# A change to a kernel

A Trainium2 kernel in raw Bass. Each change is traced through the code before it is run; then its result is given, and at the end why.

## The inputs

From the reference program:

~~~python
kernel_name = 'mk_vit_tower_cls_d1_tok_img512_r4_650008'
~~~

The reference program's inputs, by name, type and shape:

~~~text
x: float32 [64, 3, 224, 224]
cls_tok: float32 [1, 1, 128]
L0_tok_W_main: float32 [64, 768]
L0_tok_b_main: float32 [64]
L0_tok_W_sx: float32 [16, 768]
L0_tok_b_sx: float32 [16]
L0_tok_W_sy: float32 [16, 768]
L0_tok_b_sy: float32 [16]
L0_tok_ln_g: float32 [128]
L0_tok_ln_b: float32 [128]
L0_attn_w_qkv: float32 [384, 128]
L0_attn_w_proj: float32 [128, 128]
L0_attn_b_proj: float32 [128]
L0_ffn_router_w: float32 [64, 128]
L0_ffn_bias: float32 [64]
L0_ffn_shared_w_gate: float32 [2, 64, 128]
L0_ffn_shared_w_up: float32 [2, 64, 128]
L0_ffn_shared_w_down: float32 [2, 128, 64]
L0_ffn_w_gate: float32 [64, 64, 128]
L0_ffn_w_up: float32 [64, 64, 128]
L0_ffn_w_down: float32 [64, 128, 64]
~~~

## The kernel

This version passes the check below. Parts that the changes do not touch are left out, as marked.

~~~python
from contextlib import ExitStack
import concourse.bass as bass
from concourse import mybir
F32 = mybir.dt.float32
F32R = mybir.dt.float32r
BF16 = mybir.dt.bfloat16
ALU = mybir.AluOpType
ACT = mybir.ActivationFunctionType
AX_X = mybir.AxisListType.X
D = 128
HEADS, HD = 8, 16
PS, HP = 16, 8
GRID = 14
NTOK = 1 + GRID * GRID
PAIR = 2 * NTOK
COLS = PAIR + 2
T = 99
START = [0, T, NTOK, NTOK + T]
WIDTH = [T, NTOK - T, T, NTOK - T]
EXPERTS, TOPK, F = 64, 6, 64
ROUTED = EXPERTS // 2
UNITS = ROUTED + 1
EPS = 1e-5
GATE_EPS = 1e-9
LOWEST = -104.0
FILLER = -1e30
CHOSEN = 1.0
CREDITS_Y = 2
ROUTE_STEPS = 13
CONV_AT = {22: 1, 23: 2, 25: 1, 26: 2, 27: 1, 28: 1}
def vit_layer(nc, x, conv_w, conv_b, masks, perm, ident, cls_tok, ln_g, ln_b, w_qk, w_v, w_p, b_proj,
              w_r, b_r, w_gate, w_up, w_down, select, before, out):
    B = x.shape[0]
    PAIRS = B // 2
    CAPACITY = float(max(1, int(B * NTOK * TOPK * 2.0 / EXPERTS)))
    with ExitStack() as ctx:
        def sb(name, shape, dt=F32):
            return ctx.enter_context(nc.sbuf_tensor(name, shape, dt))
        def sem(name):
            return ctx.enter_context(nc.semaphore(name))
        def sems(name, n):
            return [sem(f"{name}{i}") for i in range(n)]
        gate_ps = ctx.enter_context(nc.psum_tensor("gate_ps", [128, 512], F32))
        up_ps = ctx.enter_context(nc.psum_tensor("up_ps", [128, 512], F32))
        share_ps = ctx.enter_context(nc.psum_tensor("share_ps", [128, 512], F32))
        y_ps = ctx.enter_context(nc.psum_tensor("y_ps", [128, 512], F32))
        A = ctx.enter_context(nc.psum_tensor("A", [128, 4, 512], F32))
        SCORES = A[0:T, 0:2, 0:PAIR].rearrange("p a (h k) -> p a h k", h=2)
# ... lines 49 to 67 left out
        up_lo = sb("up_lo", [128, UNITS, 128], F32R)
        down_sb = sb("down_sb", [128, UNITS, 128])
        stage = down_sb[:].rearrange("p u m -> p (u m)")
        select_sb = sb("select_sb", [128, ROUTED, 128], F32R)
        image = sb("image", [96, 2 * GRID, GRID * PS])
        raw = sb("raw", [128, COLS])
        pad_y = sb("pad_y", [128, 2, 16, 16])
        pad_x = sb("pad_x", [128, 2, 16, 16])
        bn = sb("bn", [T, 3, 4, 6])
# ... lines 77 to 80 left out
        xn = sb("xn", [T, 4, 128])
        xT1 = sb("xT1", [128, COLS])
        q_sb = sb("q_sb", [128, 2, COLS])
        k_sb = sb("k_sb", [128, 2, 4, PAIR])
        v_sb = sb("v_sb", [T, 4, HEADS, 32])
        negmax = sb("negmax", [T, 8, 4])
        sums = sb("sums", [T, 4, HEADS])
# ... lines 88 to 90 left out
        prob = sb("prob", [T, 4, NTOK + 1])
        probT = sb("probT", [T, 2, 2, 4, T])
        heads = sb("heads", [128, 2, COLS])
# ... lines 94 to 96 left out
        xT2 = sb("xT2", [128, COLS])
# ... lines 98 to 108 left out
        slot = logit
        kept = marked[:, :, 0:EXPERTS]
        counts = sb("counts", [T, EXPERTS])
        share_tok = sb("share_tok", [T, 4, 128], F32R)
        share_sb = sb("share_sb", [128, PAIR], F32R)
        x_hi = sb("x_hi", [128, PAIR], F32R)
        x_lo = sb("x_lo", [128, PAIR], F32R)
        tanh = sb("tanh", [128, 2, PAIR])
        hidden = sb("hidden", [128, 3, PAIR])
# ... lines 118 to 120 left out
        stage_in = sem("stage_in")
        split_step = sem("split_step")
        presets = sem("presets")
        image_in = sem("image_in")
        conv_done = sem("conv_done")
        conv_read = sem("conv_read")
# ... lines 127 to 132 left out
        rstd_ready = sems("rstd_ready", 3)
# ... lines 134 to 137 left out
        h0_biased = sem("h0_biased")
# ... lines 139 to 142 left out
        qk_ready = sems("qk_ready", 4)
        v_done = sem("v_done")
        v_ready = sem("v_ready")
# ... lines 146 to 148 left out
        pt_done = [sems("pt_done_a", 8), sems("pt_done_b", 8)]
        pt_ready = [sems("pt_ready_a", 8), sems("pt_ready_b", 8)]
        pv_done = sems("pv_done", 8)
        pv_read = sems("pv_read", 8)
# ... lines 153 to 168 left out
        share_hi = sem("share_hi")
        share_tok_ready = sem("share_tok_ready")
# ... lines 171 to 176 left out
        up_done = sem("up_done")
        share_done = sem("share_done")
        tanh_done = sem("tanh_done")
        silu_done = sem("silu_done")
        gated_done = sem("gated_done")
        hidden_done = sem("hidden_done")
        y_done = sem("y_done")
        y_read = sem("y_read")
# ... lines 185 to 188 left out
        NCONST = 17
        x_view = x.rearrange("(p b) c (t y) x -> p c y b t x", b=2, y=PS)
        out_view = out.rearrange("(p b) t d -> p t b d", b=2)
        IMAGE = 12 * 16
        STORED = 2 * 16
        def combo(c):
            return c // 4, c // 2 % 2, c % 2
        def hold(eng, sem_, value):
            eng.wait_ge(sem_, value)
            eng.nop(nofuse=True)
        block = ctx.enter_context(nc.Block())
        @block.sync
        def _(sp):
            for dst, src in ((conv_sb[:], conv_w.rearrange("p (a b) -> p a b", a=HP)),
                             (conv_bias[:], conv_b), (mask_sb[:], masks), (perm_sb[:], perm),
                             (id_sb[:], ident), (cls_sb[:], cls_tok),
                             (wqk_sb[:], w_qk.rearrange("p (a b) -> p a b", a=4)), (wv_sb[:], w_v),
                             (wp_sb[:], w_p.rearrange("p (a b) -> p a b", a=2)), (wr_sb[:], w_r),
                             (before_f, before.rearrange("p (a b) -> p a b", a=2))):
                sp.dma_start(dst, src).then_inc(consts_in, 16)
            def load_image(p):
                for g in range(2):
                    w = GRID * PS - HP * g
                    for c in range(3):
                        for b in range(2):
                            sp.dma_start(image[48 * g + 16 * c:48 * g + 16 * c + 16, GRID * b:GRID * (b + 1), 0:w],
                                         x_view[p, c, :, b, :, HP * g:HP * g + w]).then_inc(image_in, 16)
            load_image(0)
            for dst, src in ((lng_sb, ln_g), (lnb_sb, ln_b), (bproj_sb, b_proj), (brout_sb, b_r)):
                sp.dma_start(dst[:], src).then_inc(consts_in, 16)
            sp.dma_start(stage, w_gate).then_inc(stage_in, 16)
            sp.wait_ge(split_step, 2)
            sp.dma_start(stage, w_up).then_inc(stage_in, 16)
            sp.wait_ge(split_step, 4)
            sp.dma_start(stage[:, 0:ROUTED * 128], select).then_inc(stage_in, 16)
            sp.wait_ge(split_step, 5)
            sp.dma_start(stage, w_down).then_inc(weights_in, 16)
            sp.wait_ge(conv_done, 1)
            load_image(1)
            def store(p):
                sp.wait_ge(out_added, p + 1 + CREDITS_Y)
                for half in range(2):
                    w = WIDTH[half]
                    sp.dma_start(out_view[p, T * half:T * half + w],
                                 out_sb[0:w].rearrange("t (b h) d -> t h b d", h=2)[:, half]
                                 ).then_inc(out_stored, 16)
                sp.wait_ge(out_stored, STORED * (p + 1))
                sp.sem_inc(out_free, 1)
            with sp.Fori(0, PAIRS - 2) as p:
                sp.wait_ge(conv_done, p + 2)
                load_image(p + 2)
                store(p)
            store(PAIRS - 2)
            store(PAIRS - 1)
        @block.tensor
        def _(pe):
            mm, tr = nc.tensor.matmul, nc.tensor.transpose
            ident_t = id_sb[0:T, 0:T]
            def conv(lo, hi):
                for px in range(lo, hi):
                    last = mm(A[:, 0, 0:2 * GRID * GRID].rearrange("p (t x) -> p t x", x=GRID),
                              conv_sb[:, px, :],
                              image[:].rearrange("p t (x q) -> p t x q", q=PS)[:, :, :, px],
                              start=(px == 0), stop=(px == HP - 1))
                return last
            def tokens_to_features(dst, src):
                for j in range(4):
                    w = WIDTH[j]
                    last = tr(dst[:, START[j]:START[j] + w], src[0:w, j, :], id_sb[0:w, 0:w])
                return last
            def scores(c):
                b, g, half = combo(c)
                j = 2 * b + half
                for r in range(4):
                    last = mm(SCORES[:, r // 2, r % 2], q_sb[:, g, START[j]:START[j] + T],
                              k_sb[:, g, r, NTOK * b:NTOK * (b + 1)], start=True, stop=True)
                last.then_inc(scores_done[c], 1)
            def transpose_probs(c, kt):
                for r in range(4):
                    last = tr(A[0:T, 2, T * r:T * (r + 1)], prob[:, r, T * kt:T * kt + T], ident_t)
                last.then_inc(pt_done[kt][c], 1)
            def weigh_values(c):
                b, g, half = combo(c)
                for r in range(4):
                    for kt in range(2):
                        w = WIDTH[kt]
                        last = mm(A[32 * r:32 * r + 32, 3, 0:T],
                                  v_sb[0:w, 2 * b + kt, 4 * g + r, :], probT[0:w, c % 2, kt, r, :],
                                  start=(kt == 0), stop=(kt == 1), tile_position=(0, 32 * r))
                last.then_inc(pv_done[c], 1)
            def conv_part(u, pixels):
                if u in CONV_AT:
                    lo = sum(n for at, n in CONV_AT.items() if at < u)
                    if lo == 0:
                        pe.wait_ge(image_in, pixels)
                    last = conv(lo, lo + CONV_AT[u])
                    if lo + CONV_AT[u] == HP:
                        last.then_inc(conv_done, 1)
            def attention(u, v):
                if u == 1:
                    pe.wait_ge(raw_ready, v)
                    for j in range(4):
# ... lines 291 to 296 left out
                if u in (7, 8):
                    if u == 7:
                        pe.wait_ge(xT1_ready, v)
                    for n in (2 * (u - 7), 2 * (u - 7) + 1):
                        mm(A[:, (3 + n) % 4, 0:PAIR], wqk_sb[:, n, :], xT1[:, 0:PAIR],
                           start=True, stop=True).then_inc(qk_done[n], 1)
                if u == 9:
                    pe.wait_ge(qk_ready[0], v)
                    for j in range(4):
                        last = mm(A[0:T, 3, 128 * j:128 * j + 128], xT1[:, START[j]:START[j] + T], wv_sb[:],
                                  start=True, stop=True)
                    last.then_inc(v_done, 1)
                if 11 <= u < 19:
                    c = u - 11
                    pe.wait_ge(exp_done[c], v)
                    if c:
                        pe.wait_ge(pt_ready[1][c - 1], v)
                    transpose_probs(c, 0)
                if 10 <= u < 18:
                    if u == 10:
                        for n in range(4):
                            pe.wait_ge(qk_ready[n], v)
                        pe.wait_ge(v_ready, v)
                    scores(u - 10)
                if 11 <= u < 19:
                    c = u - 11
                    pe.wait_ge(pt_ready[0][c], v)
                    transpose_probs(c, 1)
                if 12 <= u < 20:
                    c = u - 12
                    if c == 7:
                        pe.wait_ge(pt_ready[1][c], v)
                    if c:
                        pe.wait_ge(pv_read[c - 1], v)
                    weigh_values(c)
                if u == 20:
                    pe.wait_ge(rwide_ready, v)
                    for g in range(2):
# ... lines 335 to 360 left out
                if u == UNITS:
                    pe.wait_ge(share_tok_ready, v)
                    tokens_to_features(A[:, 3, :], share_tok[:].bitcast(F32)).then_inc(share_t, 1)
            def expert_in(i, n1, v):
                if i == 0:
                    pe.wait_ge(x_lo_ready, v)
                pe.wait_ge(silu_done, n1)
                for w, xs, s, e in ((gate_hi, x_lo, True, False), (gate_lo, x_hi, False, False),
                                    (gate_hi, x_hi, False, True)):
                    last = mm(gate_ps[:, 0:PAIR], w[:, i, :], xs[:], start=s, stop=e)
                last.then_inc(gate_done, 1)
                pe.wait_ge(gated_done, n1)
                for w, xs, s, e in ((up_hi, x_lo, True, False), (up_lo, x_hi, False, False),
                                    (up_hi, x_hi, False, True)):
                    last = mm(up_ps[:, 0:PAIR], w[:, i, :], xs[:], start=s, stop=e)
                last.then_inc(up_done, 1)
            def spread_share(i, n1, v):
                if i == 0:
                    pe.wait_ge(share_sb_ready, v)
                pe.wait_ge(hidden_done, n1)
                if i < ROUTED:
                    mm(share_ps[:, 0:PAIR], select_sb[:, i, :], share_sb[:], start=True, stop=True
                       ).then_inc(share_done, 1)
                else:
                    pe.nop().then_inc(share_done, 1)
            def expert_out(i):
                last = mm(y_ps[:, 0:PAIR], down_sb[:, i, :], hidden[:, i % 3, :],
                          start=(i == 0), stop=(i == UNITS - 1))
                if i == UNITS - 1:
                    last.then_inc(y_done, 1)
            def experts_and_attention(v, base, v_next, pixels):
                for i in range(UNITS):
                    expert_in(i, base + (i + 1), v)
                    if i >= 2:
                        expert_out(i - 2)
                    spread_share(i, base + (i + 1), v)
                    if v_next is not None:
                        attention(i, v_next)
                    if pixels is not None:
                        conv_part(i, pixels)
                expert_out(UNITS - 2)
                if v_next is not None:
                    attention(UNITS, v_next)
                pe.wait_ge(hidden_done, base + (UNITS + 1))
                expert_out(UNITS - 1)
                pe.wait_ge(y_read, v)
                for j in range(4):
                    last = tr(A[0:T, 2, 128 * j:128 * j + 128], y_sb[:, START[j]:START[j] + T], id_sb[:])
                last.then_inc(y_t, 1)
            pe.wait_ge(consts_in, 16 * 15)
            pe.wait_ge(presets, 5)
            pe.wait_ge(image_in, IMAGE)
            conv(0, HP).then_inc(conv_done, 1)
            for u in range(UNITS):
                attention(u, 1)
                conv_part(u, 2 * IMAGE)
            attention(UNITS, 1)
            pe.wait_ge(weights_in, 16)
            pe.wait_ge(split_step, 5)
            with pe.Fori(0, PAIRS - 2) as p:
                experts_and_attention(pe.snap(p + 1), pe.snap(p * UNITS), pe.snap(p + 2), IMAGE * (p + 3))
            experts_and_attention(PAIRS - 1, (PAIRS - 2) * UNITS, PAIRS, None)
            experts_and_attention(PAIRS, (PAIRS - 1) * UNITS, None, None)
        @block.scalar
        def _(act):
            go = nc.scalar.activation
            def patches(part, v):
                bank = A[:, 0, 0:2 * GRID * GRID]
                if part == 0:
                    act.wait_ge(conv_done, v)
                if part < 2:
                    pad = (pad_y, pad_x)[part]
                    for to, of in ((64, 96), (96, 64)):
                        go(pad[to:to + 32, :, 1:1 + GRID, 1:1 + GRID],
                           bank[of:of + 32].rearrange("p (b t x) -> p b t x", b=2, x=GRID), ACT.Copy,
                           scale=mask_sb[of:of + 32, part:part + 1])
                else:
                    go(raw[:, 0:PAIR].rearrange("p (b n) -> p b n", b=2)[:, :, 1:NTOK],
                       bank.rearrange("p (b n) -> p b n", b=2), ACT.Identity, bias=conv_bias[:, 0:1]
                       ).then_inc(conv_read, 1)
            def attention(u, v, v_conv):
                if u == 6:
                    act.wait_ge(xn1_t, v)
                    go(xT1[:, 0:PAIR], A[:, 2, 0:PAIR], ACT.Copy).then_inc(xT1_ready, 1)
                if u in (7, 8):
                    n = 2 * (u - 7) + 1
                    act.wait_ge(qk_done[n], v)
                    for r in range(4):
                        last = go(k_sb[32 * r:32 * r + 32, n // 2, r, :],
                                  A[32 * r:32 * r + 32, (3 + n) % 4, 0:PAIR], ACT.Copy)
                    last.then_inc(qk_ready[n], 1)
                if u == 9:
                    act.wait_ge(v_done, v)
                    go(v_sb[:, :, :, 0:HD], A[0:T, 3, :].rearrange("p (j h d) -> p j h d", j=4, h=HEADS), ACT.Copy
                       ).then_inc(v_ready, 1)
                if 11 <= u < 19:
                    c = u - 11
                    act.wait_ge(pt_done[0][c], v)
                    go(probT[:, c % 2, 0], A[0:T, 2, 0:4 * T].rearrange("p (r q) -> p r q", r=4), ACT.Copy
                       ).then_inc(pt_ready[0][c], 1)
                if 10 <= u < 18:
                    c = u - 10
                    b, g, half = combo(c)
                    act.wait_ge(max_ready[c], v)
                    if c:
                        act.wait_ge(pt_done[1][c - 1], v)
                    for r in range(4):
                        last = go(prob[:, r, 0:NTOK], SCORES[:, r // 2, r % 2], ACT.Exp,
                                  bias=negmax[:, c, r:r + 1],
                                  accum_out=sums[:, 2 * b + half, 4 * g + r:4 * g + r + 1])
                    last.then_inc(exp_done[c], 1)
                if u == 24:
                    act.wait_ge(xn2_t, v)
                    go(xT2[:, 0:PAIR], A[:, 1, 0:PAIR], ACT.Copy).then_inc(xT2_ready, 1)
                if u == 26:
                    act.wait_ge(shifted_ready, v)
                    go(expl[:], shifted[:, :, 0:EXPERTS], ACT.Exp).then_inc(expl_ready, 1)
                if 29 <= u < 32 and v_conv is not None:
                    patches(u - 29, v_conv)
            def expert(i, n2):
                act.wait_ge(gate_done, n2)
                go(tanh[:, i % 2, :], gate_ps[:, 0:PAIR], ACT.Tanh, scale=0.5).then_inc(tanh_done, 1)
            def hand_over(v, units):
                act.wait_ge(up_done, units)
                act.wait_ge(xT2_ready, v)
                go(x_hi[:], xT2[:, 0:PAIR], ACT.Copy).then_inc(x_hi_ready, 1)
            def take_shares(v):
                act.wait_ge(share_t, v)
                go(share_sb[:], A[:, 3, 0:PAIR], ACT.Copy).then_inc(share_sb_ready, 1)
            def read_y(v):
                act.wait_ge(y_done, v)
                go(y_sb[:, 0:PAIR], y_ps[:, 0:PAIR], ACT.Copy).then_inc(y_read, 1)
            act.wait_ge(consts_in, 16 * 15)
            act.wait_ge(presets, 5)
            act.sem_inc(tanh_done, 1)
            for part in range(3):
# ... lines 497 to 500 left out
            take_shares(1)
            def experts_and_attention(base, v, v_next, v_conv):
                for i in range(UNITS):
                    expert(i, base + (i + 2))
                    attention(i, v_next, v_conv)
                hand_over(v_next, base + (UNITS + 1))
                take_shares(v_next)
                read_y(v)
# ... lines 509 to 515 left out
        def _(dve):
            V = nc.vector
            def statistics(k, src, v):
                for j in range(4):
                    last = V.bn_stats(bn[:, k, j, :], src[:, j, :])
                last.then_inc(bn_done[k], 1)
                hold(dve, bn_done[k], v)
                for j in range(4):
                    last = V.bn_aggr(mv[:, k, j, :], bn[:, k, j, :])
                last.then_inc(var_ready[k], 1)
            def normalise(k, dst, src, v):
                dve.wait_ge(rstd_ready[k], v)
                for j in range(4):
                    last = V.tensor_scalar(dst[:, j, :], src[:, j, :], mv[:, k, j, 0:1], rstd[:, k, j:j + 1],
                                           ALU.subtract, ALU.mult)
                return last
            def attention(u, v, route):
# ... lines 533 to 543 left out
                if u in (7, 8):
                    n = 2 * (u - 7)
                    dve.wait_ge(qk_done[n], v)
                    V.tensor_scalar(q_sb[:, n // 2, 0:PAIR], A[:, (3 + n) % 4, 0:PAIR], HD ** -0.5, None, ALU.mult
                                    ).then_inc(qk_ready[n], 1)
                if 10 <= u < 18:
                    c = u - 10
                    dve.wait_ge(scores_done[c], v)
                    V.tensor_reduce(negmax[:, c, :].rearrange("p (a h) -> p a h", a=2), SCORES, AX_X, ALU.max,
                                    negate=True).then_inc(max_ready[c], 1)
                if 11 <= u < 19:
                    c = u - 11
                    dve.wait_ge(pt_done[1][c], v)
                    V.tensor_copy(probT[:, c % 2, 1], A[0:T, 2, 0:4 * T].rearrange("p (r q) -> p r q", r=4)
                                  ).then_inc(pt_ready[1][c], 1)
                if 12 <= u < 20:
                    c = u - 12
                    b, g, half = combo(c)
                    j = 2 * b + half
                    dve.wait_ge(pv_done[c], v)
                    V.tensor_copy(heads[:, g, START[j]:START[j] + WIDTH[j]], A[:, 3, 0:WIDTH[j]]
                                  ).then_inc(pv_read[c], 1)
                if u == 18:
                    dve.wait_ge(exp_done[7], v)
                    V.reciprocal(rinv[:], sums[:]).then_inc(rinv_done, 1)
# ... lines 569 to 576 left out
                if u == 20:
                    dve.wait_ge(rwide_t, v)
                    dve.wait_ge(pv_read[7], v)
                    for g in range(2):
                        last = V.tensor_tensor(heads[:, g, 0:PAIR], heads[:, g, 0:PAIR], A[:, g, 0:PAIR], ALU.mult)
                    last.then_inc(heads_ready, 1)
                if u == 21:
                    dve.wait_ge(proj_done, v)
                    dve.wait_ge(h0_biased, v)
                    dve.wait_ge(resid_copied, v)
                    V.tensor_tensor(h1[:].rearrange("p j d -> p (j d)"), A[0:T, 2, :],
# ... lines 588 to 593 left out
                if u == 25:
# ... lines 595 to 601 left out
                    V.tensor_tensor(logit[:], logit[:], lmax[:].unsqueeze(2).to_broadcast([T, 4, EXPERTS]),
                                    ALU.subtract).then_inc(route_step, 1)
                    dve.wait_ge(route_step, route + 3)
                    V.tensor_scalar(shifted[:, :, 0:EXPERTS], logit[:], LOWEST, None, ALU.max
# ... lines 606 to 646 left out
                                    ).then_inc(route_step, 1)
                if u == 30:
                    dve.wait_ge(route_step, route + 13)
                    V.tensor_copy(share_tok[:, :, 0:EXPERTS], slot[:]).then_inc(share_hi, 1)
                    dve.wait_ge(share_hi, v)
                    V.tensor_tensor(share_tok[:, :, EXPERTS:], slot[:], share_tok[:, :, 0:EXPERTS].bitcast(F32),
                                    ALU.subtract).then_inc(share_tok_ready, 1)
            def expert(i, n2):
                h = hidden[:, i % 3, :]
                dve.wait_ge(tanh_done, n2)
                V.scalar_tensor_tensor(h, tanh[:, i % 2, :], 1.0, gate_ps[:, 0:PAIR], ALU.add, ALU.mult
                                       ).then_inc(silu_done, 1)
                dve.wait_ge(silu_done, n2)
                dve.wait_ge(up_done, n2)
                V.tensor_tensor(h, h, up_ps[:, 0:PAIR], ALU.mult).then_inc(gated_done, 1)
                dve.wait_ge(gated_done, n2)
                if i < ROUTED:
                    dve.wait_ge(share_done, n2)
                    V.tensor_tensor(h, h, share_ps[:, 0:PAIR], ALU.mult).then_inc(hidden_done, 1)
                else:
                    V.tensor_scalar(h, h, 0.25, None, ALU.mult).then_inc(hidden_done, 1)
            def add_output(v):
                dve.wait_ge(y_t, v)
                dve.wait_ge(resid_copied, v + 1)
                dve.wait_ge(out_free, v + 1)
                V.tensor_tensor(out_sb[:].rearrange("p j d -> p (j d)"), A[0:T, 2, :],
                                resid[:].rearrange("p j d -> p (j d)"), ALU.add).then_inc(out_added, 1)
            for t in (raw[:], pad_y[:], pad_x[:], xT1[:], q_sb[:], k_sb[:], v_sb[:], prob[:], heads[:], xT2[:], counts[:]):
                V.memset(t, 0.0)
            V.memset(topr[:], FILLER)
            V.memset(shifted[:], FILLER)
# ... lines 678 to 690 left out
            for n, (hi, lo) in enumerate(((gate_hi, gate_lo), (up_hi, up_lo))):
                flat = hi[:].rearrange("p u m -> p (u m)")
                dve.wait_ge(stage_in, 16 * (n + 1))
                V.tensor_copy(flat, stage).then_inc(split_step, 1)
                dve.wait_ge(split_step, 2 * n + 1)
                V.tensor_tensor(lo[:].rearrange("p u m -> p (u m)"), stage, flat.bitcast(F32), ALU.subtract
                                ).then_inc(split_step, 1)
            dve.wait_ge(stage_in, 48)
            V.tensor_copy(select_sb[:].rearrange("p u m -> p (u m)"), stage[:, 0:ROUTED * 128]).then_inc(split_step, 1)
            for u in range(UNITS):
                attention(u, 1, 0)
            def experts_and_attention(base, v, v_next, route):
                for i in range(UNITS):
                    expert(i, base + (i + 2))
                    attention(i, v_next, route)
                add_output(v)
# ... lines 707 to 714 left out
        def _(pool):
            G = nc.gpsimd
            def root(k, v):
                hold(pool, var_ready[k], v)
                G.tensor_scalar(var_eps[:, k, :], mv[:, k, :, 1], EPS, None, ALU.add).then_inc(eps_added[k], 1)
                pool.wait_ge(eps_added[k], v)
                G.tensor_tensor(rstd[:, k, :], var_eps[:, k, :], half_neg[:], ALU.pow).then_inc(rstd_ready[k], 1)
            def neighbours(v):
                pool.wait_ge(conv_read, v)
                for pad, sem_, places in ((pad_y, raw_step, ((64, 2, 1), (96, 0, 1))),
                                          (pad_x, raw_ready, ((64, 1, 2), (96, 1, 0)))):
                    for at, dy, dx in places:
                        dst = raw[at:at + 32, 0:PAIR].rearrange("p (b n) -> p b n", b=2)[:, :, 1:NTOK].rearrange(
                            "p b (t x) -> p b t x", x=GRID)
                        last = G.tensor_tensor(dst, dst, pad[at:at + 32, :, dy:dy + GRID, dx:dx + GRID], ALU.add)
                    last.then_inc(sem_, 1)
                    pool.wait_ge(sem_, v)
            def attention(u, v, v_conv):
                if u == 1:
                    root(0, v)
                if u == 2:
                    pool.wait_ge(z_ready, v)
                    G.tensor_tensor(xn[:], xn[:], lng_sb[:].unsqueeze(1).to_broadcast([T, 4, 128]), ALU.mult
                                    ).then_inc(scaled, 1)
                    pool.wait_ge(scaled, v)
                    G.tensor_tensor(h0[:], xn[:], lnb_sb[:].unsqueeze(1).to_broadcast([T, 4, 128]), ALU.add).then_inc(shifted_h0, 1)
                    hold(pool, shifted_h0, v)
                    G.tensor_copy(h0[0:1, 2, :], cls_sb[:])
                    G.tensor_copy(h0[0:1, 0, :], cls_sb[:]).then_inc(h0_ready, 1)
                if u == 4:
                    root(1, v)
                if u == 5:
                    pool.wait_ge(xn1_ready, v)
                    G.tensor_tensor(h0[:], h0[:], bproj_sb[:].unsqueeze(1).to_broadcast([T, 4, 128]), ALU.add).then_inc(h0_biased, 1)
                if u == 22:
                    root(2, v)
                if u == 31 and v_conv is not None:
                    pool.wait_ge(rstd_ready[2], v)
                    neighbours(v_conv)
            def hand_over(v):
                pool.wait_ge(x_hi_ready, v)
                G.tensor_tensor(x_lo[:], xT2[:, 0:PAIR], x_hi[:].bitcast(F32), ALU.subtract).then_inc(x_lo_ready, 1)
                pool.wait_ge(h1_ready, v)
                hold(pool, out_added, v + 1)
                G.tensor_copy(resid[:], h1[:]).then_inc(resid_copied, 1)
            pool.wait_ge(consts_in, 16 * 15)
            pool.wait_ge(presets, 5)
            neighbours(1)
            for u in range(UNITS):
                attention(u, 1, 2)
            hand_over(1)
            with pool.Fori(0, PAIRS - 2) as p:
                v_next, v_conv = pool.snap(p + 2), pool.snap(p + 3)
                for i in range(UNITS):
                    attention(i, v_next, v_conv)
                hand_over(v_next)
            for i in range(UNITS):
                attention(i, PAIRS, None)
            hand_over(PAIRS)
def kernel(**inputs):
    import numpy as np
    import concourse.bacc as bacc
    from concourse.bass_utils import run_bass_kernel_spmd as run
    a = {k: np.asarray(v) for k, v in inputs.items()}
    f4 = np.float32
    P = PS
    main = a["L0_tok_W_main"].reshape(64, 3, P, 2, HP).transpose(3, 1, 2, 4, 0)
    sy = a["L0_tok_W_sy"].reshape(16, 3, P, 2, HP).transpose(3, 1, 2, 4, 0)
    sx = a["L0_tok_W_sx"].reshape(16, 3, P, 2, HP).transpose(3, 1, 2, 4, 0)
    conv = np.zeros((2, 3, P, HP, 128), f4)
    conv[..., 0:64] = main
    conv[:, :, HP:, :, 64:80] = sy[:, :, :HP]
    conv[1, ..., 80:96] = sx[0]
    conv[:, :, :HP, :, 96:112] = sy[:, :, HP:]
    conv[0, ..., 112:128] = sx[1]
    bm, bx, by = a["L0_tok_b_main"], a["L0_tok_b_sx"], a["L0_tok_b_sy"]
    conv_b = np.concatenate([bm, by, bx, by, bx]).reshape(128, 1)
    masks = np.zeros((4, 2, 16, 2), f4)
    masks[:, 0, :, 0] = 1
    masks[:, 1, :, 1] = 1
    perm = np.zeros((128, 128), f4)
    order = np.concatenate([np.arange(64), np.arange(96, 112), np.arange(64, 80), np.arange(112, 128),
                            np.arange(80, 96)])
    perm[np.arange(128), order] = 1
    qkv = a["L0_attn_w_qkv"].reshape(3, 2, 4, HD, D)
    w_qk = np.zeros((D, 2, 2, 4, 32), f4)
    w_qk[..., 0:HD] = qkv[0:2].transpose(4, 1, 0, 2, 3)
    w_p = np.zeros((2, 4, 32, D), f4)
    w_p[:, :, 0:HD, :] = a["L0_attn_w_proj"].T.reshape(2, 4, HD, D)
    def by_feature(routed, shared):
        return np.concatenate([routed.reshape(-1, D), shared.reshape(-1, D)]).T
    down = np.concatenate([a["L0_ffn_w_down"], a["L0_ffn_shared_w_down"]]).transpose(0, 2, 1)
    select = np.zeros((2, EXPERTS, EXPERTS, F), f4)
    select[:, np.arange(EXPERTS), np.arange(EXPERTS), :] = 0.5
    before = np.ones((T, 2, T), f4)
    before[:, 0, :] = np.triu(np.ones((T, T), f4), 1)
    arrays = {
        "x": a["x"], "conv_w": conv.reshape(96, HP * 128), "conv_b": conv_b, "masks": masks.reshape(128, 2),
        "perm": perm, "ident": np.eye(128, dtype=f4), "cls_tok": a["cls_tok"].reshape(1, D),
        "ln_g": np.broadcast_to(a["L0_tok_ln_g"], (T, D)), "ln_b": np.broadcast_to(a["L0_tok_ln_b"], (T, D)),
        "w_qk": w_qk.reshape(D, 512), "w_v": qkv[2].reshape(D, D).T,
        "w_p": w_p.reshape(2, 128, D).transpose(1, 0, 2).reshape(128, 256),
        "b_proj": np.broadcast_to(a["L0_attn_b_proj"], (T, D)),
        "w_r": a["L0_ffn_router_w"].T, "b_r": np.broadcast_to(a["L0_ffn_bias"], (T, EXPERTS)),
        "w_gate": by_feature(a["L0_ffn_w_gate"], a["L0_ffn_shared_w_gate"]),
        "w_up": by_feature(a["L0_ffn_w_up"], a["L0_ffn_shared_w_up"]),
        "w_down": down.reshape(UNITS, 128, D).transpose(1, 0, 2).reshape(128, UNITS * D),
        "select": select.reshape(128, EXPERTS * F), "before": before.reshape(T, 2 * T),
    }
    arrays = {k: np.ascontiguousarray(v) for k, v in arrays.items()}
    nc = bacc.Bacc("TRN2", target_bir_lowering=False, num_devices=1)
    args = [nc.dram_tensor(f"in_{k}", v.shape, mybir.dt.from_np(v.dtype), kind="ExternalInput").ap()
            for k, v in arrays.items()]
    shape = (a["x"].shape[0], NTOK, D)
    args.append(nc.dram_tensor("out_0", shape, F32, kind="ExternalOutput").ap())
    vit_layer(nc, **dict(zip(list(arrays) + ["out"], args)))
    r = run(nc, [{f"in_{k}": v for k, v in arrays.items()}], core_ids=[0])
    return r.results[0]["out_0"]
~~~

## The check

Each version is built for the chip and then run in the instruction-level simulator with its race detector on. The run must end, and the outputs must be finite and agree with the reference within bounds. A version can fail by a data race, a semaphore race, a deadlock, NaN or inf, wrong values, a read of memory that it has not written, or a refusal by the build. The simulator fills memory that was never written with NaN and refuses most reads of bytes that still belong to an earlier tile. The race detector takes semaphore waits and drains, with what follows from them, as order. Queue order serves between TensorE's matmuls and transposes, except in the row-tile case below; on another engine it does not order a compute instruction's write after an earlier compute instruction's read, whatever the distance. It also counts as data races, when nothing orders them, two engines on one PSUM bank and 32-partition quadrant, reads included; two matmuls from different row tiles of one tiling mode into one bank and quadrant; and two Pool instructions in which different Q7 cores both read or both write the same 16 partitions, the cores being counted from each operand's start partition. A wait on an engine's compute instruction covers its earlier compute instructions. Most reads of SBUF or PSUM bytes last written under another tensor's name are refused, padding included.

## Change 1, to the kernel above

~~~diff
--- before.py
+++ after.py
@@ -27,7 +27,8 @@
 CHOSEN = 1.0
 CREDITS_Y = 2
 ROUTE_STEPS = 13
-CONV_AT = {22: 1, 23: 2, 25: 1, 26: 2, 27: 1, 28: 1}
+CONV_AT = {1: 2, 2: 2, 3: 2, 4: 2}
+BY_POOL = [24, 25, 26, 27, 28, 29, 30, 31]
 def vit_layer(nc, x, conv_w, conv_b, masks, perm, ident, cls_tok, ln_g, ln_b, w_qk, w_v, w_p, b_proj,
               w_r, b_r, w_gate, w_up, w_down, select, before, out):
     B = x.shape[0]
@@ -68,7 +69,7 @@
         up_lo = sb("up_lo", [128, UNITS, 128], F32R)
         down_sb = sb("down_sb", [128, UNITS, 128])
         stage = down_sb[:].rearrange("p u m -> p (u m)")
-        select_sb = sb("select_sb", [128, ROUTED, 128], F32R)
+        select_sb = sb("select_sb", [128, 8, 128], F32R)
         image = sb("image", [96, 2 * GRID, GRID * PS])
         raw = sb("raw", [128, COLS])
         pad_y = sb("pad_y", [128, 2, 16, 16])
@@ -81,7 +82,7 @@
         xn = sb("xn", [T, 4, 128])
         xT1 = sb("xT1", [128, COLS])
         q_sb = sb("q_sb", [128, 2, COLS])
-        k_sb = sb("k_sb", [128, 2, 4, PAIR])
+        k_sb = sb("k_sb", [128, 2, PAIR])
         v_sb = sb("v_sb", [T, 4, HEADS, 32])
         negmax = sb("negmax", [T, 8, 4])
         sums = sb("sums", [T, 4, HEADS])
@@ -177,6 +178,7 @@
         up_done = sem("up_done")
         share_done = sem("share_done")
         tanh_done = sem("tanh_done")
+        share_copied = sem("share_copied")
         silu_done = sem("silu_done")
         gated_done = sem("gated_done")
         hidden_done = sem("hidden_done")
@@ -220,11 +222,12 @@
             sp.wait_ge(split_step, 2)
             sp.dma_start(stage, w_up).then_inc(stage_in, 16)
             sp.wait_ge(split_step, 4)
-            sp.dma_start(stage[:, 0:ROUTED * 128], select).then_inc(stage_in, 16)
+            sp.dma_start(stage[:, 0:8 * 128], select).then_inc(stage_in, 16)
             sp.wait_ge(split_step, 5)
             sp.dma_start(stage, w_down).then_inc(weights_in, 16)
-            sp.wait_ge(conv_done, 1)
-            load_image(1)
+            for p in (1, 2):
+                sp.wait_ge(conv_done, p)
+                load_image(p)
             def store(p):
                 sp.wait_ge(out_added, p + 1 + CREDITS_Y)
                 for half in range(2):
@@ -234,12 +237,12 @@
                                  ).then_inc(out_stored, 16)
                 sp.wait_ge(out_stored, STORED * (p + 1))
                 sp.sem_inc(out_free, 1)
-            with sp.Fori(0, PAIRS - 2) as p:
-                sp.wait_ge(conv_done, p + 2)
-                load_image(p + 2)
+            with sp.Fori(0, PAIRS - 3) as p:
+                sp.wait_ge(conv_done, p + 3)
+                load_image(p + 3)
                 store(p)
-            store(PAIRS - 2)
-            store(PAIRS - 1)
+            for p in range(PAIRS - 3, PAIRS):
+                store(p)
         @block.tensor
         def _(pe):
             mm, tr = nc.tensor.matmul, nc.tensor.transpose
@@ -260,8 +263,10 @@
                 b, g, half = combo(c)
                 j = 2 * b + half
                 for r in range(4):
-                    last = mm(SCORES[:, r // 2, r % 2], q_sb[:, g, START[j]:START[j] + T],
-                              k_sb[:, g, r, NTOK * b:NTOK * (b + 1)], start=True, stop=True)
+                    at = slice(32 * r, 32 * r + 32)
+                    last = mm(SCORES[:, r // 2, r % 2], q_sb[at, g, START[j]:START[j] + T],
+                              k_sb[at, g, NTOK * b:NTOK * (b + 1)], start=True, stop=True,
+                              tile_position=(32 * r, 0))
                 last.then_inc(scores_done[c], 1)
             def transpose_probs(c, kt):
                 for r in range(4):
@@ -284,7 +289,7 @@
                     last = conv(lo, lo + CONV_AT[u])
                     if lo + CONV_AT[u] == HP:
                         last.then_inc(conv_done, 1)
-            def attention(u, v):
+            def attention(u, v, v_conv=None):
                 if u == 1:
                     pe.wait_ge(raw_ready, v)
                     for j in range(4):
@@ -297,6 +302,8 @@
                 if u in (7, 8):
                     if u == 7:
                         pe.wait_ge(xT1_ready, v)
+                        if v_conv is not None:
+                            pe.wait_ge(conv_read, v_conv)
                     for n in (2 * (u - 7), 2 * (u - 7) + 1):
                         mm(A[:, (3 + n) % 4, 0:PAIR], wqk_sb[:, n, :], xT1[:, 0:PAIR],
                            start=True, stop=True).then_inc(qk_done[n], 1)
@@ -306,11 +313,15 @@
                         last = mm(A[0:T, 3, 128 * j:128 * j + 128], xT1[:, START[j]:START[j] + T], wv_sb[:],
                                   start=True, stop=True)
                     last.then_inc(v_done, 1)
+                if 12 <= u < 20:
+                    c = u - 12
+                    pe.wait_ge(pt_ready[1][c], v)
+                    if c:
+                        pe.wait_ge(pv_read[c - 1], v)
+                    weigh_values(c)
                 if 11 <= u < 19:
                     c = u - 11
                     pe.wait_ge(exp_done[c], v)
-                    if c:
-                        pe.wait_ge(pt_ready[1][c - 1], v)
                     transpose_probs(c, 0)
                 if 10 <= u < 18:
                     if u == 10:
@@ -322,13 +333,6 @@
                     c = u - 11
                     pe.wait_ge(pt_ready[0][c], v)
                     transpose_probs(c, 1)
-                if 12 <= u < 20:
-                    c = u - 12
-                    if c == 7:
-                        pe.wait_ge(pt_ready[1][c], v)
-                    if c:
-                        pe.wait_ge(pv_read[c - 1], v)
-                    weigh_values(c)
                 if u == 20:
                     pe.wait_ge(rwide_ready, v)
                     for g in range(2):
@@ -379,8 +383,9 @@
                     pe.wait_ge(share_sb_ready, v)
                 pe.wait_ge(hidden_done, n1)
                 if i < ROUTED:
-                    mm(share_ps[:, 0:PAIR], select_sb[:, i, :], share_sb[:], start=True, stop=True
-                       ).then_inc(share_done, 1)
+                    at = 32 * (i // 8)
+                    mm(share_ps[:, 0:PAIR], select_sb[at:at + 32, i % 8, :], share_sb[at:at + 32, :],
+                       start=True, stop=True, tile_position=(at, 0)).then_inc(share_done, 1)
                 else:
                     pe.nop().then_inc(share_done, 1)
             def expert_out(i):
@@ -388,14 +393,14 @@
                           start=(i == 0), stop=(i == UNITS - 1))
                 if i == UNITS - 1:
                     last.then_inc(y_done, 1)
-            def experts_and_attention(v, base, v_next, pixels):
+            def experts_and_attention(v, base, v_next, v_conv, pixels):
                 for i in range(UNITS):
                     expert_in(i, base + (i + 1), v)
                     if i >= 2:
                         expert_out(i - 2)
                     spread_share(i, base + (i + 1), v)
                     if v_next is not None:
-                        attention(i, v_next)
+                        attention(i, v_next, v_conv)
                     if pixels is not None:
                         conv_part(i, pixels)
                 expert_out(UNITS - 2)
@@ -412,15 +417,16 @@
             pe.wait_ge(image_in, IMAGE)
             conv(0, HP).then_inc(conv_done, 1)
             for u in range(UNITS):
-                attention(u, 1)
+                attention(u, 1, 2)
                 conv_part(u, 2 * IMAGE)
             attention(UNITS, 1)
             pe.wait_ge(weights_in, 16)
             pe.wait_ge(split_step, 5)
             with pe.Fori(0, PAIRS - 2) as p:
-                experts_and_attention(pe.snap(p + 1), pe.snap(p * UNITS), pe.snap(p + 2), IMAGE * (p + 3))
-            experts_and_attention(PAIRS - 1, (PAIRS - 2) * UNITS, PAIRS, None)
-            experts_and_attention(PAIRS, (PAIRS - 1) * UNITS, None, None)
+                experts_and_attention(pe.snap(p + 1), pe.snap(p * UNITS), pe.snap(p + 2), pe.snap(p + 3),
+                                      IMAGE * (p + 3))
+            experts_and_attention(PAIRS - 1, (PAIRS - 2) * UNITS, PAIRS, None, None)
+            experts_and_attention(PAIRS, (PAIRS - 1) * UNITS, None, None, None)
         @block.scalar
         def _(act):
             go = nc.scalar.activation
@@ -445,21 +451,13 @@
                 if u in (7, 8):
                     n = 2 * (u - 7) + 1
                     act.wait_ge(qk_done[n], v)
-                    for r in range(4):
-                        last = go(k_sb[32 * r:32 * r + 32, n // 2, r, :],
-                                  A[32 * r:32 * r + 32, (3 + n) % 4, 0:PAIR], ACT.Copy)
-                    last.then_inc(qk_ready[n], 1)
+                    go(k_sb[:, n // 2, :], A[:, (3 + n) % 4, 0:PAIR], ACT.Copy).then_inc(qk_ready[n], 1)
                 if u == 9:
                     act.wait_ge(v_done, v)
                     go(v_sb[:, :, :, 0:HD], A[0:T, 3, :].rearrange("p (j h d) -> p j h d", j=4, h=HEADS), ACT.Copy
                        ).then_inc(v_ready, 1)
                 if 11 <= u < 19:
                     c = u - 11
-                    act.wait_ge(pt_done[0][c], v)
-                    go(probT[:, c % 2, 0], A[0:T, 2, 0:4 * T].rearrange("p (r q) -> p r q", r=4), ACT.Copy
-                       ).then_inc(pt_ready[0][c], 1)
-                if 10 <= u < 18:
-                    c = u - 10
                     b, g, half = combo(c)
                     act.wait_ge(max_ready[c], v)
                     if c:
@@ -469,17 +467,25 @@
                                   bias=negmax[:, c, r:r + 1],
                                   accum_out=sums[:, 2 * b + half, 4 * g + r:4 * g + r + 1])
                     last.then_inc(exp_done[c], 1)
+                    act.wait_ge(pt_done[0][c], v)
+                    go(probT[:, c % 2, 0], A[0:T, 2, 0:4 * T].rearrange("p (r q) -> p r q", r=4), ACT.Copy
+                       ).then_inc(pt_ready[0][c], 1)
                 if u == 24:
                     act.wait_ge(xn2_t, v)
                     go(xT2[:, 0:PAIR], A[:, 1, 0:PAIR], ACT.Copy).then_inc(xT2_ready, 1)
                 if u == 26:
                     act.wait_ge(shifted_ready, v)
                     go(expl[:], shifted[:, :, 0:EXPERTS], ACT.Exp).then_inc(expl_ready, 1)
-                if 29 <= u < 32 and v_conv is not None:
-                    patches(u - 29, v_conv)
+                if u == 5 and v_conv is not None:
+                    for part in range(3):
+                        patches(part, v_conv)
             def expert(i, n2):
                 act.wait_ge(gate_done, n2)
                 go(tanh[:, i % 2, :], gate_ps[:, 0:PAIR], ACT.Tanh, scale=0.5).then_inc(tanh_done, 1)
+                if i in BY_POOL:
+                    act.wait_ge(silu_done, n2)
+                    act.wait_ge(share_done, n2)
+                    go(tanh[:, i % 2, :], share_ps[:, 0:PAIR], ACT.Copy).then_inc(share_copied, 1)
             def hand_over(v, units):
                 act.wait_ge(up_done, units)
                 act.wait_ge(xT2_ready, v)
@@ -546,6 +552,13 @@
                     dve.wait_ge(qk_done[n], v)
                     V.tensor_scalar(q_sb[:, n // 2, 0:PAIR], A[:, (3 + n) % 4, 0:PAIR], HD ** -0.5, None, ALU.mult
                                     ).then_inc(qk_ready[n], 1)
+                if 12 <= u < 20:
+                    c = u - 12
+                    b, g, half = combo(c)
+                    j = 2 * b + half
+                    dve.wait_ge(pv_done[c], v)
+                    V.tensor_copy(heads[:, g, START[j]:START[j] + WIDTH[j]], A[:, 3, 0:WIDTH[j]]
+                                  ).then_inc(pv_read[c], 1)
                 if 10 <= u < 18:
                     c = u - 10
                     dve.wait_ge(scores_done[c], v)
@@ -556,13 +569,6 @@
                     dve.wait_ge(pt_done[1][c], v)
                     V.tensor_copy(probT[:, c % 2, 1], A[0:T, 2, 0:4 * T].rearrange("p (r q) -> p r q", r=4)
                                   ).then_inc(pt_ready[1][c], 1)
-                if 12 <= u < 20:
-                    c = u - 12
-                    b, g, half = combo(c)
-                    j = 2 * b + half
-                    dve.wait_ge(pv_done[c], v)
-                    V.tensor_copy(heads[:, g, START[j]:START[j] + WIDTH[j]], A[:, 3, 0:WIDTH[j]]
-                                  ).then_inc(pv_read[c], 1)
                 if u == 18:
                     dve.wait_ge(exp_done[7], v)
                     V.reciprocal(rinv[:], sums[:]).then_inc(rinv_done, 1)
@@ -647,10 +653,16 @@
                                     ).then_inc(route_step, 1)
                 if u == 30:
                     dve.wait_ge(route_step, route + 13)
-                    V.tensor_copy(share_tok[:, :, 0:EXPERTS], slot[:]).then_inc(share_hi, 1)
+                    hi, lo = (share_tok[:, :, 0:128].rearrange("p j (g a e) -> p j g a e", g=4, a=2)[:, :, :, part, :]
+                              for part in range(2))
+                    share = slot[:].rearrange("p j (g e) -> p j g e", g=4)
+                    for j in range(4):
+                        last = V.tensor_copy(hi[:, j], share[:, j])
+                    last.then_inc(share_hi, 1)
                     dve.wait_ge(share_hi, v)
-                    V.tensor_tensor(share_tok[:, :, EXPERTS:], slot[:], share_tok[:, :, 0:EXPERTS].bitcast(F32),
-                                    ALU.subtract).then_inc(share_tok_ready, 1)
+                    for j in range(4):
+                        last = V.tensor_tensor(lo[:, j], share[:, j], hi[:, j].bitcast(F32), ALU.subtract)
+                    last.then_inc(share_tok_ready, 1)
             def expert(i, n2):
                 h = hidden[:, i % 3, :]
                 dve.wait_ge(tanh_done, n2)
@@ -659,9 +671,11 @@
                 dve.wait_ge(silu_done, n2)
                 dve.wait_ge(up_done, n2)
                 V.tensor_tensor(h, h, up_ps[:, 0:PAIR], ALU.mult).then_inc(gated_done, 1)
+                if i in BY_POOL:
+                    return
                 dve.wait_ge(gated_done, n2)
+                dve.wait_ge(share_done, n2)
                 if i < ROUTED:
-                    dve.wait_ge(share_done, n2)
                     V.tensor_tensor(h, h, share_ps[:, 0:PAIR], ALU.mult).then_inc(hidden_done, 1)
                 else:
                     V.tensor_scalar(h, h, 0.25, None, ALU.mult).then_inc(hidden_done, 1)
@@ -671,7 +685,7 @@
                 dve.wait_ge(out_free, v + 1)
                 V.tensor_tensor(out_sb[:].rearrange("p j d -> p (j d)"), A[0:T, 2, :],
                                 resid[:].rearrange("p j d -> p (j d)"), ALU.add).then_inc(out_added, 1)
-            for t in (raw[:], pad_y[:], pad_x[:], xT1[:], q_sb[:], k_sb[:], v_sb[:], prob[:], heads[:], xT2[:], counts[:]):
+            for t in (raw[:], pad_y[:], pad_x[:], xT1[:], q_sb[:], v_sb[:], prob[:], heads[:], xT2[:], counts[:]):
                 V.memset(t, 0.0)
             V.memset(topr[:], FILLER)
             V.memset(shifted[:], FILLER)
@@ -696,7 +710,7 @@
                 V.tensor_tensor(lo[:].rearrange("p u m -> p (u m)"), stage, flat.bitcast(F32), ALU.subtract
                                 ).then_inc(split_step, 1)
             dve.wait_ge(stage_in, 48)
-            V.tensor_copy(select_sb[:].rearrange("p u m -> p (u m)"), stage[:, 0:ROUTED * 128]).then_inc(split_step, 1)
+            V.tensor_copy(select_sb[:].rearrange("p u m -> p (u m)"), stage[:, 0:8 * 128]).then_inc(split_step, 1)
             for u in range(UNITS):
                 attention(u, 1, 0)
             def experts_and_attention(base, v, v_next, route):
@@ -748,9 +762,15 @@
                     G.tensor_tensor(h0[:], h0[:], bproj_sb[:].unsqueeze(1).to_broadcast([T, 4, 128]), ALU.add).then_inc(h0_biased, 1)
                 if u == 22:
                     root(2, v)
-                if u == 31 and v_conv is not None:
-                    pool.wait_ge(rstd_ready[2], v)
+                if u == 6 and v_conv is not None:
+                    pool.wait_ge(h0_biased, v)
                     neighbours(v_conv)
+            def expert(i, n2, copies):
+                if i in BY_POOL:
+                    pool.wait_ge(gated_done, n2)
+                    pool.wait_ge(share_copied, copies + (BY_POOL.index(i) + 1))
+                    G.tensor_tensor(hidden[:, i % 3, :], hidden[:, i % 3, :], tanh[:, i % 2, :], ALU.mult
+                                    ).then_inc(hidden_done, 1)
             def hand_over(v):
                 pool.wait_ge(x_hi_ready, v)
                 G.tensor_tensor(x_lo[:], xT2[:, 0:PAIR], x_hi[:].bitcast(F32), ALU.subtract).then_inc(x_lo_ready, 1)
@@ -763,14 +783,17 @@
             for u in range(UNITS):
                 attention(u, 1, 2)
             hand_over(1)
-            with pool.Fori(0, PAIRS - 2) as p:
-                v_next, v_conv = pool.snap(p + 2), pool.snap(p + 3)
+            def experts_and_attention(base, copies, v_next, v_conv):
                 for i in range(UNITS):
+                    expert(i, base + (i + 2), copies)
                     attention(i, v_next, v_conv)
                 hand_over(v_next)
+            with pool.Fori(0, PAIRS - 2) as p:
+                experts_and_attention(pool.snap(p * UNITS), pool.snap(p * len(BY_POOL)),
+                                      pool.snap(p + 2), pool.snap(p + 3))
+            experts_and_attention((PAIRS - 2) * UNITS, (PAIRS - 2) * len(BY_POOL), PAIRS, None)
             for i in range(UNITS):
-                attention(i, PAIRS, None)
-            hand_over(PAIRS)
+                expert(i, (PAIRS - 1) * UNITS + i + 2, (PAIRS - 1) * len(BY_POOL))
 def kernel(**inputs):
     import numpy as np
     import concourse.bacc as bacc
@@ -804,8 +827,8 @@
     def by_feature(routed, shared):
         return np.concatenate([routed.reshape(-1, D), shared.reshape(-1, D)]).T
     down = np.concatenate([a["L0_ffn_w_down"], a["L0_ffn_shared_w_down"]]).transpose(0, 2, 1)
-    select = np.zeros((2, EXPERTS, EXPERTS, F), f4)
-    select[:, np.arange(EXPERTS), np.arange(EXPERTS), :] = 0.5
+    select = np.zeros((4, 2, 16, 16, F), f4)
+    select[:, :, np.arange(16), np.arange(16), :] = 0.5
     before = np.ones((T, 2, T), f4)
     before[:, 0, :] = np.triu(np.ones((T, T), f4), 1)
     arrays = {
@@ -819,7 +842,7 @@
         "w_gate": by_feature(a["L0_ffn_w_gate"], a["L0_ffn_shared_w_gate"]),
         "w_up": by_feature(a["L0_ffn_w_up"], a["L0_ffn_shared_w_up"]),
         "w_down": down.reshape(UNITS, 128, D).transpose(1, 0, 2).reshape(128, UNITS * D),
-        "select": select.reshape(128, EXPERTS * F), "before": before.reshape(T, 2 * T),
+        "select": select.reshape(128, 16 * F), "before": before.reshape(T, 2 * T),
     }
     arrays = {k: np.ascontiguousarray(v) for k, v in arrays.items()}
     nc = bacc.Bacc("TRN2", target_bir_lowering=False, num_devices=1)
~~~

### Trace

1. The hunks, in order.
- `CONV_AT` moves the convolution to units 1 to 4; `BY_POOL` names units 24 to 31.
- `select_sb` shrinks to [128, 8, 128]; `k_sb` to [128, 2, PAIR].
- New semaphore `share_copied`.
- Sync: `select` load of 8·128 columns; images 1 and 2 load before the loop, which runs `PAIRS - 3` trips.
- `scores`: operands cut to 32 partitions, `tile_position=(32 * r, 0)`, output in banks 0 and 1 of `A`.
- TensorE `attention`: parameter `v_conv`, a wait on `conv_read` at u = 7, `weigh_values` moved ahead of the transposes, one `pt_ready[1]` wait removed.
- `spread_share`: 32-row matmul into `share_ps` at row tile `32 * (i // 8)`.
- TensorE callers pass `v_conv`.
- ScalarE: one copy into `k_sb`; Exp moved to u = 11..18; `patches` at u = 5; `share_ps` copied into `tanh` for `BY_POOL` units.
- VectorE: `heads` copy moved first; `share_tok` regrouped; early return for `BY_POOL`; `share_done` wait for every other unit; `k_sb` memset dropped; shorter `select_sb` copy.
- Pool: `neighbours` at u = 6; new `expert` incrementing `hidden_done`; new callers.
- Host: `select` becomes (4, 2, 16, 16, F).

2. The prologue convolution. Do bank 0 and `image` stay ordered? TensorE runs `conv(0, HP)`, `conv_done` = 1. Sync waits `conv_done >= 1` and loads image 1 (12 DMAs, `image_in` 192 → 384). At u = 1 TensorE executes `pe.wait_ge(raw_ready, v)` with v = 1; `raw_ready` follows `pool.wait_ge(conv_read, v)`, so ScalarE's reads of bank 0 are complete. `conv_part(1, 2 * IMAGE)` has `lo` = 0 and waits for 384. The parts cover px 0–1, 2–3, 4–5, 6–7; at u = 4, `lo + 2 == HP`, so `conv_done` = 2. Sync then loads image 2 (576). In the loop, trip p = 0 waits `IMAGE * 3` = 576 and trip p = `PAIRS - 3` waits `IMAGE * PAIRS`; Sync's last trip, p = `PAIRS - 4`, loads image `PAIRS - 1`, bringing the total to `IMAGE * PAIRS`. The counts agree. The body of TensorE's `attention` for u = 1 to 6 is partly left out, so its use of bank 0 is not traced.

3. The reuse of bank 0 at u = 7. n = 1 writes `A[:, (3 + 1) % 4]`, bank 0. ScalarE's `patches(2, v_conv)` increments `conv_read` on its last read, and the new `pe.wait_ge(conv_read, v_conv)` stands before the matmul: value 2 in the prologue, p + 3 in the loop. That wait closes it.

4. The `k_sb` copy. n = 1 reads bank 0 into `k_sb[:, 0, :]`, n = 3 reads bank 2 into `k_sb[:, 1, :]`: all 128 partitions, all 394 columns. Every byte `scores` reads is written under the name `k_sb` before `pe.wait_ge(qk_ready[n], v)` at u = 10, so the dropped memset leaves nothing unwritten.

5. `scores(0)` in the prologue, u = 10. `SCORES = A[0:T, 0:2, 0:PAIR]` viewed as `p a h k`, h = 2, k = 197. The index `SCORES[:, r // 2, r % 2]` gives:
- r = 0: row tile 0, bank 0, columns 0–196;
- r = 1: row tile 32, bank 0, columns 197–393;
- r = 2: row tile 64, bank 1, columns 0–196;
- r = 3: row tile 96, bank 1, columns 197–393.

The stationary operand is `q_sb[at, g, START[j]:START[j] + T]`, [32, 99], so every output covers partitions 0–98, quadrants 0 to 3. Operand start partitions match `tile_position=(32 * r, 0)`. Before the change all four matmuls used the whole array with K = 128 and queue order sufficed. Does anything order r = 0 against r = 1 now? The loop body is the one `mm` call; the only increment is `last.then_inc(scores_done[c], 1)` after r = 3, and no wait or drain lies between the four. The Trainium skill, "PSUM — Partial Sum Buffer", states that different row tiles cannot access one bank at the same time, that software must synchronise them, and that two such writes into one bank and quadrant raise a collision. The check names the same case as a data race. Disjoint columns do not help, since the unit is bank and quadrant. r = 0 with r = 1 collide in bank 0, r = 2 with r = 3 in bank 1, on the first call.

6. Is u = 10 reached, or does the build or a hang come first? An output of 99 partitions from partition 0 with a 32-row operand has column position 0, equal to the output's start partition; whether a 32-row by 128-column tile is accepted, the Trainium skill says only through its row-tiling measurements (K = 32, operands at 32i), which support it. For u = 5 to 9: ScalarE's `patches` waits `conv_done >= 2` (u = 4), Pool's `neighbours(2)` waits `conv_read >= 2` after `h0_biased`. No printed wait points forward to a later unit.

7. The attention reordering. ScalarE's Exp for c now sits at u = c + 11, before `act.wait_ge(pt_done[0][c], v)`. TensorE at u = 11 waits `exp_done[0]`, transposes, runs `scores(1)`, then waits `pt_ready[0][0]`. `scores(1)` overwrites banks 0 and 1 after `exp_done[0]`, which follows `max_ready[0]`. At u = 12, `pe.wait_ge(pt_ready[1][c], v)` with c = 0 precedes `transpose_probs(1, 0)` and so replaces the removed wait on bank 2. Ordered and free of cycles.

8. `spread_share`. Units 7 and 8 write `share_ps` from row tiles 0 and 32. Between them stands `pe.wait_ge(hidden_done, n1)`: for i = 8, p = 0 the value is 9, one above the eight units finished (the offsets n1 = base + i + 1, n2 = base + i + 2 imply a preset of 1, set in lines left out). `hidden_done` of unit 7 follows `dve.wait_ge(share_done, n2)`. This row-tile change is ordered by semaphore, unlike step 5.

9. The share layout. Partition 32g + 16a + e of `share_sb` holds the high (a = 0) or low part of expert 16g + e. Unit i = 9 has `at` = 32, slot 1, so columns select e = 2 and 3, experts 18 and 19 = 2i, 2i + 1. Unit 31: `at` = 96, slot 7, experts 62 and 63. The mapping is right.

10. The `BY_POOL` path. Pool reads `hidden` and `tanh`, both SBUF from partition 0. ScalarE overwrites `tanh[:, i % 2]` after `silu_done`. Its Tanh of unit i + 2 waits `gate_done` of i + 2, issued on TensorE after `spread_share(i + 1)` waited for `hidden_done` of unit i. `share_copied` counts 8 per pair, matching `copies + index + 1`. `hidden_done` now has two incrementers; unit 32's VectorE increment follows the new `share_done` wait, which comes from `pe.nop()` after TensorE's wait on unit 31. Any weakness here lies after the prologue.

11. Weighing. The collision of step 5 is structural, present on every schedule, and met at u = 10 of the prologue, before any expert code runs. A refusal of the tile shape or a hazard in the unseen part of u = 1 to 6 would come earlier, but no printed line shows one. The forecast is a data race on PSUM banks 0 and 1 in `scores`.

Verdict before the run: it fails with a data race (chance of passing: 3 in 100).

### Result

The version failed with a data race.

~~~text
PsumBankConflict: PSUM bank conflict (core 0): PE WRITE(A) and the earlier PE WRITE(A) both use PSUM bank 4, partitions 0-31, and nothing orders them: the earlier instruction is PE instruction #33 and engine PE is only synchronized with PE instructions through #32. PSUM collision: two Tensor Engine matmuls from different row tiles (stationary operands at SBUF partitions 0 and 32, tiling mode 32x128) write the same PSUM bank quadrant (partitions 0-98 and 0-98) without ordering. The PE array runs different row tiles of one tiling mode concurrently; on trn2 this is NRT error 1004 (PSUM_COLLISION) at 4 or more fp32 columns per matmul and silently wrong sums at 1-2 columns.
Prior Instruction I-263 :  PE Matmult wait:S[v_ready]>=1 out=[dt.float32@A_set:[[2048, 99], [1, 197]]] in=[dt.float32@k_sb_set:[[788, 32], [1, 197]], dt.float32@q_sb_set:[[792, 32], [1, 99]]] start_tensor_calc=True stop_tensor_calc=True tile_size=(32, 128) tile_position=(0, 0) 
Current Instruction I-264 :  PE Matmult out=[dt.float32@A_set+197:[[2048, 99], [1, 197]]] in=[dt.float32@k_sb_set+25216:[[788, 32], [1, 197]], dt.float32@q_sb_set+25344:[[792, 32], [1, 99]]] start_tensor_calc=True stop_tensor_calc=True tile_size=(32, 128) tile_position=(32, 0) 
~~~

## Trying a fix

Step 5 found this fault. The prior I-263 (k_sb and q_sb offset 0, tile_position (0, 0)) is r = 0; the current I-264, tile_position (32, 0), output `A_set+197`, is r = 1. Both write bank 4, `A`'s first. A repair can order r = 0 before r = 1 and r = 2 before r = 3.

~~~diff
--- before.py
+++ after.py
@@ -260,8 +260,11 @@
                     last = tr(dst[:, START[j]:START[j] + w], src[0:w, j, :], id_sb[0:w, 0:w])
                 return last
-            def scores(c):
+            def scores(c, v):
                 b, g, half = combo(c)
                 j = 2 * b + half
-                for r in range(4):
+                for r in (0, 2, 1, 3):
+                    if r == 1:
+                        last.then_inc(scores_done[c], 1)
+                        pe.wait_ge(scores_done[c], 2 * v)
                     at = slice(32 * r, 32 * r + 32)
                     last = mm(SCORES[:, r // 2, r % 2], q_sb[at, g, START[j]:START[j] + T],
@@ -329,5 +332,5 @@
                             pe.wait_ge(qk_ready[n], v)
                         pe.wait_ge(v_ready, v)
-                    scores(u - 10)
+                    scores(u - 10, v)
                 if 11 <= u < 19:
                     c = u - 11
@@ -415,4 +418,6 @@
             pe.wait_ge(consts_in, 16 * 15)
             pe.wait_ge(presets, 5)
+            for done in scores_done:
+                pe.sem_inc(done, 1)
             pe.wait_ge(image_in, IMAGE)
             conv(0, HP).then_inc(conv_done, 1)
@@ -562,5 +567,5 @@
                 if 10 <= u < 18:
                     c = u - 10
-                    dve.wait_ge(scores_done[c], v)
+                    dve.wait_ge(scores_done[c], 2 * v + 1)
                     V.tensor_reduce(negmax[:, c, :].rearrange("p (a h) -> p a h", a=2), SCORES, AX_X, ALU.max,
                                     negate=True).then_inc(max_ready[c], 1)
~~~

Heads 0 and 2 take different banks; TensorE waits for head 2, which covers head 0, before heads 1 and 3. `scores_done[c]` starts at 1 and rises twice per pair, so its half value is 2v and its full value 2v + 1, the one VectorE now awaits. No semaphore is added. Risks: a left-out wait on `scores_done`, the doubled register expressions, and faults hidden behind this stop in the unseen lines or the Pool path. Chance of passing: 80 in 100.

The patched version passed the check.

The pass confirms the order between the row tiles: a wait inside `scores` now separates the writes to each bank, though the patched version was not run on a chip. The patch cures the fault and keeps the compact `k_sb` and the 32-row operands. It gives up the overlap of heads 0 and 2 with heads 1 and 3; head 1 also waits for head 2, which its own bank does not ask for. The order 0, 2, 1, 3 was not tested apart from the wait. The printed lines show no other place to mend.

## Why change 1 failed

The rule stands in the check and in the Trainium skill, "PSUM — Partial Sum Buffer": different row tiles may not write one bank and quadrant at the same time, and software has to order them. In the passing kernel the same outputs were safe because every matmul used all 128 rows, where queue order holds. A chip would be harmed too: error 1004 is reported from 4 fp32 columns per matmul, and these write 197 (not run on a chip).

The trace in hindsight. The forecast was right, and step 5 decided it. Its second pair, r = 2 with r = 3 in `A[:, 1]`, follows from the same rule but is unreported; the patched version orders both pairs. The result settles the doubts of steps 6 and 11: the build accepted `tile_size=(32, 128)`, and u = 1 to 9 ran without an earlier fault. The patched version keeps the lines of steps 7 to 10, apart from the inside of `scores` and the count VectorE awaits on `scores_done`, and its pass supports them in the simulator only. Steps 2 and 6 rested on left-out lines of `attention`; steps 8 and 10 on an inferred preset of 1.

To carry over. When full-array matmuls are cut to row tiles by `tile_position`, list the PSUM bank and quadrants of each output: two matmuls from different row tiles of one tiling mode that share a bank and quadrant need a semaphore wait, or other synchronisation that covers the earlier one's completion, between them, since disjoint columns and queue order do not separate them.
